# A change to a kernel

A Trainium2 kernel in raw Bass. Each change is traced through the code before it is run; then its result is given, and at the end why.

## The inputs

The reference program's inputs, by name, type and shape:

~~~text
x: float32 [1250, 1024]
src: int32 [20000]
dst: int32 [20000]
L0_gnn_W: float32 [1024, 1024]
L0_gnn_b: float32 [1024]
L0_ffn_gate_w: float32 [8, 1024]
L0_ffn_w1: float32 [512, 8, 1024]
L0_ffn_b1: float32 [8, 512]
L0_ffn_w2: float32 [1024, 8, 512]
L0_ffn_b2: float32 [8, 1024]
L1_gnn_W_self0: float32 [1024, 1024]
L1_gnn_W_neigh0: float32 [1024, 1024]
L1_gnn_b0: float32 [1024]
L1_gnn_W_self1: float32 [1024, 1024]
L1_gnn_W_neigh1: float32 [1024, 1024]
L1_gnn_b1: float32 [1024]
L1_ffn_w_gate: float32 [512, 1024]
L1_ffn_w_up: float32 [512, 1024]
L1_ffn_w_down: float32 [1024, 512]
~~~

## The kernel

This version passes the check below. Parts that the changes do not touch are left out, as marked.

~~~python
import math
from contextlib import ExitStack
import concourse.bass as bass
from concourse import mybir
P = 128
F32 = mybir.dt.float32
F16 = mybir.dt.float16
I32 = mybir.dt.int32
U32 = mybir.dt.uint32
ALU = mybir.AluOpType
ACT = mybir.ActivationFunctionType
AX_X = mybir.AxisListType.X
NODES, D = 1250, 1024
EDGES = 20000
NT = -(-NODES // P)
NP = NT * P
# ... lines 17 to 27 stand in the diff
HALF = 512
COLS = [(0, 512), (512, 512), (1024, 256)]
REAL = [(0, 512), (512, 512), (1024, NODES - 1024)]
EPS = 1e-5
MAGIC = 12582912.0
AS = 8.0
WS = 64.0
class Programs:
    def sync(self, program):
        self.sp = program
# ... lines 38 to 40 left out
        self.act = program
    def tensor(self, program):
# ... lines 43 to 49 stand in the diff
            return c.enter_context(nc.sbuf_tensor(name, shape, dt))
        held, cleared = [], []
        def sem(name):
            held.append(nc.alloc_semaphore(name, num=cleared.pop(0)) if cleared else nc.alloc_semaphore(name))
            return held[-1]
# ... lines 55 to 58 left out
        X = sb("X", [P, NT, D], F32)
        BIG = sb("BIG", [P, 61440], F16)
        N = BIG[:, 38912:59392].rearrange("p (j h d) -> p j h d", j=NT, h=2)
        B0 = BIG[:, 0:NT * NP].rearrange("p (t n) -> p t n", t=NT)
        B1 = sb("B1", [P, NT, NP], F16)
        ident = sb("ident", [P, P], F16)
        ident32 = sb("ident32", [P, P], F32)
        ones32 = sb("ones32", [P, P], F32)
        bn = sb("bn", [P, NT, 2, 6], F32)
        mv = sb("mv", [P, NT, 2], F32)
# ... lines 69 to 75 stand in the diff
        dinv_back = sb("dinv_back", [P, NT], F32)
        degi = sb("degi", [P, NT], F32)
# ... lines 78 to 82 left out
        base = sb("base", [P, NT, 2], F32)
# ... lines 84 to 105 left out
        def front():
            with ExitStack() as c:
# ... lines 108 to 110 left out
                xT = BIG[:, 33280:37376].rearrange("p (s h k n) -> p s h k n", s=2, h=2, k=KD)
                iota = BIG[:, 37376:38656]
# ... lines 113 to 136 stand in the diff
                earlier = sb("earlier", [P, P], F16, c)
                ones16 = sb("ones16_f", [P, P], F16, c)
# ... lines 139 to 153 left out
                pair = scratch(F32, 2, 2, 8)
                sel, total = (scratch(F16, NT, 8) for _ in range(2))
                slot = scratch(F32, NT, 2)
                most = scratch(F32, 1)
                assert room[0] <= 28672, room
# ... lines 159 to 172 stand in the diff
                names = "h_ok h_out g_hi g_lo filled summed bank_free stats2 moments2 root2 m32_ok m_hi m_lo m_turned f_hi f_lo"
                (h_ok, h_out, g_hi, g_lo, filled, summed, bank_free, stats2, moments2, root2, m32_ok, m_hi, m_lo, m_turned, f_hi,
                 f_lo) = (sem(n) for n in names.split())
                names = "blank gate_in gate_ok routes_ok logits_ok route_a route_b neg_ok exp_ok sel_ok ranked counts_ok placed passes_ok e_hi e_lo summed_sel base_ok slots_ok sums_ok shares_ok logits_out ranks_out"
                (blank, gate_in, gate_ok, routes_ok, logits_ok, route_a, route_b, neg_ok, exp_ok, sel_ok, ranked, counts_ok, placed, passes_ok,
                 e_hi, e_lo, summed_sel, base_ok, slots_ok, sums_ok, shares_ok, logits_out, ranks_out) = (sem(f"f_{n}") for n in names.split())
                ring_in = [sem(f"ring_in{r}") for r in range(3)]
                w_in = [sem(f"w_in{r}_l0") for r in range(4)]
# ... lines 181 to 185 left out
                def logit_ps(j):
                    return ps[:, 7, 16 * j:16 * j + 16]
                def rank_ps(j):
                    return ps[:, 4, 8 * j:8 * j + 8]
                counts_ps = ps[:, 4, 80:88]
                block = Programs()
                @block.sync
# ... lines 193 to 198 stand in the diff
                        r = P if j < NT - 1 else LAST
                        sp.dma_start(X[0:r, at, :], x[j * P:j * P + r, :]).then_inc(x_in[j], 16)
# ... lines 201 to 210 left out
                    for r in range(3):
                        sp.dma_start(xs[7 * r * P:7 * (r + 1) * P, :].rearrange("(r p) d -> p r d", p=P),
                                     m32.unsqueeze(1).to_broadcast([P, 7, D])).then_inc(filled, 16)
# ... lines 214 to 219 left out
                    sp.wait_ge(hot_used, LEAST * NT)
# ... lines 221 to 226 stand in the diff
                        if j == NT - 1:
                            sp.wait_ge(x_pad, 1)
                        rows_in(j, j)
                    sp.wait_ge(h_ok, 2 * NT)
                    sp.dma_start(gate32, gate.rearrange("(k p) e -> p k e", p=P)).then_inc(gate_in, 16)
# ... lines 232 to 236 left out
                    for s in range(MR):
# ... lines 238 to 257 stand in the diff
                    pool.memset(earlier[:, :], 1.0).then_inc(routes_ok, 1)
                    pool.memset(live, 1.0).then_inc(routes_ok, 1)
                    pool.iota(spare.rearrange("p j i -> p (j i)"), [[P, 2 * NT]], base=8 * GROUP, channel_multiplier=1, allow_small_or_imprecise_dtypes=True).then_inc(routes_ok, 1)
                    pool.wait_ge(routes_ok, 5)
                    pool.affine_select(out=earlier[:, :], in_=earlier[:, :], compare_op=ALU.is_ge, fill=0.0,
                                       base=-1, pattern=[[1, P]], channel_multiplier=-1).then_inc(routes_ok, 1)
                    pool.affine_select(out=live, in_=live, compare_op=ALU.is_ge, fill=0.0,
                                       base=LAST - 1, pattern=[[0, 1]], channel_multiplier=-1).then_inc(routes_ok, 1)
# ... lines 266 to 294 left out
                def _(act):
# ... lines 296 to 298 left out
                    def norm(j):
                        act.wait_ge(root, 3 * j + 3)
                        if j:
                            act.wait_ge(lo_ok, j)
                        act.activation(n32, X[:, j % 5, :], ACT.Identity, bias=shift[:, j:j + 1], scale=rstd[:, j:j + 1]).then_inc(n32_ok, 1)
                        act.wait_ge(n32_ok, j + 1)
                        if j:
                            act.wait_ge(turned, j)
                        act.activation(n16[:, 0, :], n32, ACT.Copy).then_inc(hi_ok, 1)
                    def put(j):
                        act.wait_ge(turned, j + 1)
                        for h in range(2):
# ... lines 311 to 320 stand in the diff
                    for k in range(2, KD):
                        weight_hi(k)
# ... lines 323 to 335 stand in the diff
                            act.wait_ge(h_ok, 2 * NT)
                        act.activation(w1s[:, 2 * i:2 * i + 2, 0, :], ring[:, i % 3, :].rearrange("p (k f) -> p k f", k=2), ACT.Copy, scale=WS).then_inc(e_hi, 1)
# ... lines 338 to 389 left out
                def _(pe):
                    def turn(j):
# ... lines 392 to 394 left out
                        for h in range(2):
# ... lines 396 to 415 stand in the diff
                            if j == 0:
                                k, i3 = i // 6, i % 6
                                h, (a, b) = i3 // 3, ((0, 0), (1, 0), (0, 1))[i3 % 3]
                                if i3 == 0:
                                    pe.wait_ge(w_lo, k + 1)
                            else:
                                h, k, (a, b) = i // 24, i % 24 // 3, ((0, 0), (0, 1), (1, 0))[i % 3]
                                if i % 24 == 0:
                                    pe.wait_ge(h_out, 2 * j - 1 + h)
                            if i == 0:
                                pe.wait_ge(x_out, 2 * j + 2)
                            first, last = (i % 6 in (0, 3) and k == 0, i >= 45) if j == 0 else (i % 24 == 0, i % 24 == 23)
                            mm = pe.matmul(h_ps[:, h, :], xT[:, j % 2, a, k, :], w[:, k, b, h * HALF:(h + 1) * HALF],
                                           start=bool(first and (j or i % 3 == 0)), stop=False, skip_group_check=True)
                            if i == 47:
                                mm.then_inc(h_ok, 2 if j == 0 else 1)
# ... lines 432 to 450 stand in the diff
                                    count(RING, False).then_inc(more_used, 1)
# ... lines 452 to 468 stand in the diff
                    def turn_hi(j):
# ... lines 470 to 472 left out
                        for k in range(KD):
                            mm = pe.transpose(m_ps[0][:, k * P:(k + 1) * P], m16[j % MR][:, 0, k * P:(k + 1) * P], ident[:, :])
# ... lines 475 to 494 left out
                    def ranks(j):
# ... lines 496 to 502 left out
                        if j:
# ... lines 504 to 510 stand in the diff
                        for n in range(3):
# ... lines 512 to 548 left out
                def _(dve):
                    def moment(j):
                        dve.wait_ge(x_in[j], 16)
                        moments_of(dve, j, j, stats, moments, X[:, j % 5, :])
                    def split(j):
                        dve.wait_ge(hi_ok, j + 1)
                        dve.tensor_tensor(n16[:, 1, :], n32, n16[:, 0, :], ALU.subtract).then_inc(lo_ok, 1)
                    def weight_lo(k):
                        dve.wait_ge(w_hi, k + 1)
                        dve.scalar_tensor_tensor(w[:, k, 1, :], w_stage[:, k, :], WS, w[:, k, 0, :], ALU.mult, ALU.subtract).then_inc(w_lo, 1)
                    def leave(j, h):
                        if j == 0 and h == 0:
                            dve.wait_ge(b_in, 16)
# ... lines 562 to 660 stand in the diff
                            if s >= RING:
# ... lines 662 to 677 stand in the diff
                    def expert_lo(i):
                        dve.wait_ge(e_hi, i + 1)
                        dve.scalar_tensor_tensor(w1s[:, 2 * i:2 * i + 2, 1, :], ring[:, i % 3, :].rearrange("p (k f) -> p k f", k=2), WS,
                                                 w1s[:, 2 * i:2 * i + 2, 0, :], ALU.mult, ALU.subtract).then_inc(e_lo, 1)
# ... lines 682 to 712 left out
                    def choose(j):
                        at = 4 * j
# ... lines 715 to 736 left out
                    def settle(j):
                        at = 4 * j
# ... lines 739 to 821 left out
        def experts(front_):
            with ExitStack() as c:
# ... lines 824 to 826 left out
                W = [w_set(28672, 20480), w_set(0, 8192)]
# ... lines 828 to 837 left out
                ps = c.enter_context(nc.psum_tensor("ps_e", [P, 8, HALF], F32))
# ... lines 839 to 841 left out
                flat = ps.rearrange("p b n -> p (b n)")
# ... lines 843 to 868 left out
                def _(sp):
# ... lines 870 to 882 left out
                    def rows_in():
                        for i in range(3):
                            at, n = UNITS[i]
# ... lines 886 to 941 left out
                def _(act):
                    def split(q, q0):
                        act.wait_ge(w_in[q % 4], 16 * ((q - q0) // 4 + 1))
                        part, src = place(q, 0)
                        act.activation(part, src, ACT.Copy, scale=WS).then_inc(w_hi, 1)
                    def put(e, i):
                        act.wait_ge(x_turned, 3 * e + i + 1)
                        at, n = UNITS[i]
                        act.activation(xT[:, e % 2, 0, :, at:at + n], x_ps(0, e, i).rearrange("p (k n) -> p k n", k=KD), ACT.Copy).then_inc(x_hi, 1)
                    def hidden(m):
                        e, f, some = min(m // 4, 7), m % 4, columns(m)
# ... lines 953 to 1104 left out
                    def split(q, q0):
                        dve.wait_ge(w_hi, q - q0 + 1)
                        hi_, src = place(q, 0)
                        lo_, src = place(q, 1)
                        dve.scalar_tensor_tensor(lo_, src, WS, hi_, ALU.mult, ALU.subtract).then_inc(w_lo, 1)
# ... lines 1110 to 1212 left out
        def tail(experts_):
            with ExitStack() as c:
# ... lines 1215 to 1358 left out
                def _(act):
# ... lines 1360 to 1371 left out
                    def norm(j):
                        act.wait_ge(root, 3 * j + 3)
                        if j >= 2:
                            act.wait_ge(lo_ok, j - 1)
                        act.activation(n32[:, j % 2, :], X[:, j, :], ACT.Identity, bias=shift[:, j:j + 1], scale=rstd[:, j:j + 1]).then_inc(n32_ok, 1)
                        act.dma_start(xres[j * P:(j + 1) * P, :], X[:, j, :]).then_inc(x_st[j % 4], 16)
                        act.wait_ge(n32_ok, j + 1)
                        if j >= 2:
                            act.wait_ge(turned, 2 * j - 2)
                        act.activation(n16[:, j % 2, 0, :], n32[:, j % 2, :], ACT.Copy).then_inc(hi_ok, 1)
# ... lines 1382 to 1455 left out
                def _(pe):
# ... lines 1457 to 1494 left out
                    for i in range(8):
# ... lines 1496 to 1498 left out
                        at = slice((i % 4) * P, (i % 4 + 1) * P)
# ... lines 1500 to 1598 left out
                def _(dve):
                    def merge(j):
# ... lines 1601 to 1607 left out
                        moments_of(dve, j, j, stats, moments, X[:, j, :])
                    def lo(n):
                        q, k = 2 + n // 8, n % 8
                        dve.wait_ge(w_hi, n + 1)
                        dve.scalar_tensor_tensor(halves[:, q % 3, k, 1, :], stage[:, n % 4, :], WS, halves[:, q % 3, k, 0, :], ALU.mult, ALU.subtract).then_inc(w_lo, 1)
                    def first_lo(j):
# ... lines 1614 to 1623 stand in the diff
                    for j in range(NT + 2):
                        if 0 < j < NT - 1:
                            merge(j + 1)
                        if j < NT:
                            dve.wait_ge(hi_ok, j + 1)
                            dve.tensor_tensor(n16[:, j % 2, 1, :], n32[:, j % 2, :], n16[:, j % 2, 0, :], ALU.subtract).then_inc(lo_ok, 1)
# ... lines 1630 to 1769 left out
def kernel(**inputs):
    import numpy as np
# ... lines 1772 to 1774 left out
    def chunks(e):
# ... lines 1776 to 1781 stand in the diff
        "gate": np.asarray(inputs["L0_ffn_gate_w"]).T,
        "w1": np.asarray(inputs["L0_ffn_w1"]).transpose(1, 2, 0).reshape(8 * D, HALF),
        "b1": np.asarray(inputs["L0_ffn_b1"]).reshape(8, 4, P).transpose(2, 1, 0),
        "w2": np.asarray(inputs["L0_ffn_w2"]).transpose(1, 2, 0).reshape(8 * HALF, D),
        "b2": inputs["L0_ffn_b2"],
        "s0": inputs["L1_gnn_W_self0"], "n0": inputs["L1_gnn_W_neigh0"], "c0": np.asarray(inputs["L1_gnn_b0"]).reshape(KD, P).T,
# ... lines 1788 to 1793 stand in the diff
    out = nc.dram_tensor("out", (NODES, D), F32, kind="ExternalOutput").ap()
    gnn_ffn_kernel(nc, **aps, out=out)
    r = run(nc, [laid], core_ids=[0])
    return r.results[0]["out"]
~~~

## The check

Each version is built for the chip and then run in the instruction-level simulator with its race detector on. The run must end, and the outputs must be finite and agree with the reference within bounds. A version can fail by a data race, a semaphore race, a deadlock, NaN or inf, wrong values, a read of memory that it has not written, or a refusal by the build. The simulator fills memory that was never written with NaN and refuses most reads of bytes that still belong to an earlier tile.

## Change 1, to the kernel above

~~~diff
--- before.py
+++ after.py
@@ -17,11 +17,13 @@
 LAST = NODES - (NT - 1) * P
 CH = -(-EDGES // P)
 KD = D // P
-LEAST = 8
+LEAST = 4
 RING = 5
 MR = 6
 CHP = CH + LEAST + 1
-HOT = NP + 64
+LOW = 384
+HOT = LOW + P
+CM = 2 * P
 NOWHERE = 2047
 UNITS = [(0, 128), (128, 128), (256, 80)]
 GROUP = 336
@@ -43,7 +45,7 @@
         self.pe = program
     def vector(self, program):
         self.dve = program
-def gnn_ffn_kernel(nc, x, src, dst, l0_w, l0_b, gate, w1, b1, w2, b2, s0, n0, c0, s1, n1, c1, wg, wu, wd, out):
+def gnn_ffn_kernel(nc, x, src, dst, l0_w, l0_b, gate, w1, b1, w2, b2, s0, n0, c0, s1, n1, c1, wg, wu, wd, dst_rows, out):
     ctx = ExitStack()
     with ctx:
         def sb(name, shape, dt, c=ctx):
@@ -69,7 +71,7 @@
         rstd = sb("rstd", [P, NT], F32)
         shift = sb("shift", [P, NT], F32)
         minus_half = sb("minus_half", [P, NT], F32)
-        indeg = sb("indeg", [P, NT], F32)
+        indeg = sb("indeg", [P, 2, NT], F32)
         outdeg = sb("outdeg", [P, NT], F32)
         dinv = sb("dinv", [P, NT], F32)
         dinv8 = sb("dinv8", [P, NT], F32)
@@ -113,24 +115,35 @@
                 h32 = BIG[:, 40960:61440].bitcast(F32).rearrange("p (j d) -> p j d", j=NT)
                 w_stage = BIG[:, 40960:57344].bitcast(F32).rearrange("p (k d) -> p k d", k=KD)
                 edges_i = BIG[:, 0:4 * CHP].bitcast(I32).rearrange("p (a c) -> p a c", a=2)
-                member = BIG[:, 1024:1024 + 20 * CH].rearrange("p (t a c) -> p t a c", t=NT, a=2)
-                pick = BIG[0:NT, 4608:4608 + 8 * CH].bitcast(F32).rearrange("p (e a c) -> p e a c", e=2, a=2)
+                raw = BIG[:, 1024:1024 + 4 * CHP].bitcast(F32).rearrange("p (a c) -> p a c", a=2)
+                block_i = BIG[:, 2048:2560].bitcast(I32).rearrange("p (b e) -> p b e", b=2)
+                block_f = BIG[:, 2560:3072].bitcast(F32).rearrange("p (b e) -> p b e", b=2)
+                least = BIG[:, 3072:3076].bitcast(F32)
+                largest = BIG[:, 3076:3080].bitcast(F32)
+                first_of = BIG[:, 3080:3160].bitcast(F32)
+                last_of = BIG[:, 3160:3240].bitcast(F32)
+                below = BIG[:, 3240:3400].bitcast(F32).rearrange("p (b g) -> p b g", b=2)
+                holds = BIG[:, 3400:3480].rearrange("p (b t a) -> p b t a", b=2, a=4)
+                pick = BIG[0:NT, 3584:3584 + 16 * CH].bitcast(F32).rearrange("p (e a c) -> p e a c", e=2, a=4)
                 chunk_lo = BIG[:, 6144:6144 + 2 * CH].bitcast(F32)
                 chunk_hi = BIG[:, 7168:7168 + 2 * CH].bitcast(F32)
-                group = BIG[:, 8192:8192 + 2 * CH].bitcast(F32)
+                group = BIG[:, 8192:8192 + 2 * CHP].bitcast(F32)
+                src_tile = BIG[:, 8704:8704 + 2 * CHP].bitcast(F32)
+                src_part = BIG[:, 9216:9216 + 2 * CHP].bitcast(F32)
+                offset = BIG[:, 9728:9728 + 2 * CHP].bitcast(F32)
                 m32 = BIG[:, 59392:61440].bitcast(F32)
                 m16 = [BIG[:, at:at + 2048].rearrange("p (h d) -> p h d", h=2) for at in (12800, 14848, 16896, 18944, 20992, 36864)]
                 feat = BIG[:, 23040:27136].rearrange("p (s h k n) -> p s h k n", s=2, h=2, k=KD)
                 w1s = BIG[:, 28672:36864].rearrange("p (k h f) -> p k h f", k=KD, h=2)
-                hot = [X[:, 5:NT, :].rearrange("p j d -> p (j d)").bitcast(F16)[:, i * HOT:(i + 1) * HOT] for i in range(7)]
-                more_hot = sb("more_hot", [P, 2 * RING - 5, HOT], F16, c)
-                hot += [more_hot[:, i, :] for i in range(2 * RING - 5)]
+                hot = [X[:, 5 + i, :].bitcast(F16).rearrange("p (a n) -> p a n", a=4) for i in range(RING)]
+                more_hot = sb("more_hot", [P, 6144], F16, c)
+                hot.append(more_hot[:, 0:4 * HOT].rearrange("p (a n) -> p a n", a=4))
+                counts = more_hot[:, 4 * HOT:4 * HOT + 4 * LOW]
                 edges = sb("edges", [P, 2, CHP], F32, c)
-                band = sb("band", [P, 20], F16, c)
-                span = sb("span", [NT, 2, 2], F32, c)
-                turns = sb("turns", [NT, 2], F32, c)
-                span_i = sb("span_i", [NT, 2], I32, c)
-                ring = more_hot.rearrange("p r n -> p (r n)")[:, 0:6144].bitcast(F32).rearrange("p (r n) -> p r n", r=3)
+                span = sb("span", [NT, 2, 4], F32, c)
+                turns = sb("turns", [NT, 4], F32, c)
+                span_i = sb("span_i", [NT, 4], I32, c)
+                ring = more_hot[:, 0:6144].bitcast(F32).rearrange("p (r n) -> p r n", r=3)
                 bias = sb("bias_l0", [P, D], F32, c)
                 gate16 = sb("gate16", [P, KD, 2, 8], F16, c)
                 which = sb("which", [P, 8], F32, c)
@@ -159,14 +172,16 @@
                 degs = BIG[:, 38656:38656 + 2 * NT * NT].bitcast(F32).rearrange("p (t j) -> p t j", t=NT)
                 ps = c.enter_context(nc.psum_tensor("ps_l0", [P, 8, HALF], F32))
                 flat = ps.rearrange("p b n -> p (b n)")
-                cnt = flat[:, 0:NP]
+                cnt = flat[:, 0:4 * LOW]
                 x_ps = [ps[:, 3, :].bitcast(F16), ps[:, 4, :].bitcast(F16)]
                 h_ps = ps[:, 5:7, :]
                 m_ps = [ps[:, 5, :].bitcast(F16), ps[:, 6, :].bitcast(F16)]
-                there = ps[0:NT, 7, 0:2 * CH]
-                flip = ps[:, 7, :].bitcast(F16)[:, 0:5 * P]
-                names = "e_in b_in x_pad consts edges_f member_ok there_ok picked span_ok hot_ok hot_used more more_used cnt_free"
-                (e_in, b_in, x_pad, consts, edges_f, member_ok, there_ok, picked, span_ok, hot_ok, hot_used, more, more_used, cnt_free) = (sem(n) for n in names.split())
+                there = flat[0:NT, 6 * HALF:8 * HALF].rearrange("p (a c) -> p a c", a=4)
+                flip = ps[:, 7, :].bitcast(F16)
+                def pieces(a):
+                    return [(0, LOW, a * HALF)] if a < 3 else [(i * P, P, i * HALF + LOW) for i in range(3)]
+                names = "e_in b_in x_pad consts edges_f member_ok there_ok picked span_ok hot_ok hot_used more more_used cnt_free cm_in numbers rows_ok raw_ok split_ok"
+                (e_in, b_in, x_pad, consts, edges_f, member_ok, there_ok, picked, span_ok, hot_ok, hot_used, more, more_used, cnt_free, cm_in, numbers, rows_ok, raw_ok, split_ok) = (sem(n) for n in names.split())
                 names = "flipped flip_out deg_part own_ok deg_ok dinv_ok stats moments root n32_ok hi_ok lo_ok turned x_out w_hi w_lo"
                 (flipped, flip_out, deg_part, own_ok, deg_ok, dinv_ok, stats, moments, root, n32_ok, hi_ok, lo_ok, turned, x_out, w_hi,
                  w_lo) = (sem(n) for n in names.split())
@@ -193,6 +208,7 @@
                 def _(sp):
                     def weights(r):
                         sp.dma_start(w_stage[:, 2 * r:2 * r + 2, :], l0_w[r * 2 * P:(r + 1) * 2 * P, :].rearrange("(k p) d -> p k d", p=P)).then_inc(w_in[r], 16)
+                    sp.dma_start(block_i, dst_rows).then_inc(cm_in, 16)
                     sp.dma_start(edges_i[:, 0, :], src).then_inc(e_in, 16)
                     sp.dma_start(edges_i[:, 1, :], dst).then_inc(e_in, 16)
                     def rows_in(j, at):
@@ -221,6 +237,7 @@
                     def expert_rows(i):
                         sp.dma_start(ring[:, i % 3, :].rearrange("p (k f) -> p k f", k=2),
                                      w1[i * 2 * P:(i + 1) * 2 * P, :].rearrange("(k p) f -> p k f", p=P)).then_inc(ring_in[i % 3], 16)
+                    sp.wait_ge(flipped, 4 * NT - 2)
                     for i in range(3):
                         expert_rows(i)
                     for j in range(5, NT):
@@ -238,20 +255,30 @@
                         sp.wait_ge(stored[s], 16 * ((NT - 1 - s) // MR + 1))
                 @block.gpsimd
                 def _(pool):
-                    pool.iota(iota, [[1, NP]], base=0, channel_multiplier=0, allow_small_or_imprecise_dtypes=True).then_inc(more_used, 1)
-                    pool.memset(band[:, :], 0.0).then_inc(consts, 1)
-                    pool.iota(chunk_lo, [[1, CH]], base=-CH, channel_multiplier=0, allow_small_or_imprecise_dtypes=True).then_inc(consts, 1)
-                    pool.iota(chunk_hi, [[1, CH]], base=1, channel_multiplier=0, allow_small_or_imprecise_dtypes=True).then_inc(consts, 1)
+                    pool.memset(ident[:, :], 0.0).then_inc(consts, 1)
+                    pool.iota(first_of, [[32, 4 * NT]], base=0, channel_multiplier=0, allow_small_or_imprecise_dtypes=True).then_inc(consts, 1)
+                    pool.iota(last_of, [[32, 4 * NT]], base=31, channel_multiplier=0, allow_small_or_imprecise_dtypes=True).then_inc(consts, 1)
                     pool.wait_ge(consts, 1)
-                    pool.memset(band[:, 10:11], 1.0).then_inc(consts, 1)
-                    pool.memset(minus_half[:, :], -0.5).then_inc(consts, 1)
-                    pool.memset(ident[:, :], 0.0).then_inc(consts, 1)
-                    pool.memset(ident32[:, :], 0.0).then_inc(consts, 1)
-                    pool.memset(ones32[:, :], 1.0).then_inc(consts, 1)
-                    pool.wait_ge(consts, 8)
-                    for m in (ident, ident32):
-                        pool.affine_select(out=m[:, :], in_=m[:, :], compare_op=ALU.not_equal, fill=1.0,
-                                           base=0, pattern=[[-1, P]], channel_multiplier=1).then_inc(consts, 1)
+                    pool.affine_select(out=ident[:, :], in_=ident[:, :], compare_op=ALU.not_equal, fill=1.0,
+                                       base=0, pattern=[[-1, P]], channel_multiplier=1).then_inc(consts, 1)
+                    pool.iota(chunk_lo, [[1, CH]], base=-CH, channel_multiplier=0, allow_small_or_imprecise_dtypes=True).then_inc(numbers, 1)
+                    pool.iota(chunk_hi, [[1, CH]], base=1, channel_multiplier=0, allow_small_or_imprecise_dtypes=True).then_inc(numbers, 1)
+                    pool.iota(iota[:, 0:LOW], [[1, LOW]], base=0, channel_multiplier=0, allow_small_or_imprecise_dtypes=True).then_inc(more_used, 1)
+                    pool.wait_ge(raw_ok, 1)
+                    pool.tensor_scalar(src_tile, raw[:, 0, :], -63.5, 1 / 128, ALU.add, ALU.mult).then_inc(split_ok, 1)
+                    pool.tensor_scalar(src_part, raw[:, 0, :], -255.5, 1 / 512, ALU.add, ALU.mult).then_inc(split_ok, 1)
+                    pool.wait_ge(split_ok, 1)
+                    pool.tensor_scalar(src_tile, src_tile, MAGIC, MAGIC, ALU.add, ALU.subtract).then_inc(split_ok, 1)
+                    pool.wait_ge(split_ok, 2)
+                    pool.tensor_scalar(src_part, src_part, MAGIC, MAGIC, ALU.add, ALU.subtract).then_inc(split_ok, 1)
+                    pool.wait_ge(split_ok, 4)
+                    pool.tensor_tensor(offset, src_tile, src_part, ALU.subtract).then_inc(split_ok, 1)
+                    pool.memset(minus_half[:, :], -0.5).then_inc(numbers, 1)
+                    pool.memset(ident32[:, :], 0.0).then_inc(numbers, 1)
+                    pool.memset(ones32[:, :], 1.0).then_inc(numbers, 1)
+                    pool.wait_ge(numbers, 5)
+                    pool.affine_select(out=ident32[:, :], in_=ident32[:, :], compare_op=ALU.not_equal, fill=1.0,
+                                       base=0, pattern=[[-1, P]], channel_multiplier=1).then_inc(numbers, 1)
                     pool.memset(m32, 0.0).then_inc(blank, 1)
                     pool.iota(which[:, :], [[1, 8]], base=0, channel_multiplier=0, allow_small_or_imprecise_dtypes=True).then_inc(routes_ok, 1)
                     pool.memset(ones16[:, :], 1.0).then_inc(routes_ok, 1)
@@ -311,10 +338,17 @@
                             act.activation(xT[:, j % 2, h, :, :].rearrange("p k n -> p (k n)"), x_ps[h], ACT.Copy).then_inc(x_out, 1)
                     def counted(t):
                         act.wait_ge(hot_used, LEAST * (t + 1))
-                        act.activation(B0[:, t, :], cnt, ACT.Copy, accum_out=indeg[:, t:t + 1]).then_inc(cnt_free, 1)
-                    def flip_back(t, r):
-                        act.wait_ge(flipped, 2 * t + r + 1)
-                        act.activation(B1[:, 5 * r:5 * r + 5, t * P:(t + 1) * P], flip.rearrange("p (j n) -> p j n", j=5), ACT.Copy).then_inc(flip_out, 1)
+                        if t:
+                            act.wait_ge(flipped, 4 * t - 2)
+                        act.activation(counts, cnt, ACT.Copy).then_inc(cnt_free, 1)
+                    def flip_back(t, s):
+                        act.wait_ge(flipped, 4 * t + s + 1)
+                        if s < 2:
+                            act.activation(B1[:, :, t * P + 64 * s:t * P + 64 * s + 64].rearrange("p j (a r) -> p a j r", a=2),
+                                           flip[:, 0:6 * P].rearrange("p (a j r) -> p a j r", a=2, r=32)[:, :, 0:NT, :], ACT.Copy).then_inc(flip_out, 1)
+                        else:
+                            act.activation(B0[:, t, (s - 2) * 5 * P:(s - 1) * 5 * P], flip[:, 0:5 * P], ACT.Copy,
+                                           accum_out=indeg[:, s - 2, t:t + 1]).then_inc(flip_out, 1)
                     weight_hi(0)
                     weight_hi(1)
                     norm(0)
@@ -323,13 +357,17 @@
                     put(0)
                     for t in range(1, NT):
                         counted(t - 1)
+                        if t >= 2:
+                            flip_back(t - 2, 3)
+                        norm(t)
                         flip_back(t - 1, 0)
-                        norm(t)
                         flip_back(t - 1, 1)
                         put(t)
+                        flip_back(t - 1, 2)
                     counted(NT - 1)
-                    flip_back(NT - 1, 0)
-                    flip_back(NT - 1, 1)
+                    flip_back(NT - 2, 3)
+                    for s in range(4):
+                        flip_back(NT - 1, s)
                     def expert_hi(i):
                         act.wait_ge(ring_in[i % 3], 16 * (i // 3 + 1))
                         if i == 0:
@@ -396,20 +434,25 @@
                             for k in range(KD):
                                 mm = pe.transpose(x_ps[h][:, k * P:(k + 1) * P], n16[:, h, k * P:(k + 1) * P], ident[:, :])
                         mm.then_inc(turned, 1)
-                    def count(pair, start):
-                        for c_, wd_ in COLS:
-                            for a in range(2):
-                                one = hot[2 * pair + a]
-                                mm = pe.matmul(cnt[64 * a:64 * a + 64, c_:c_ + wd_], one[:, NP:HOT], one[:, c_:c_ + wd_], start=start, stop=False,
-                                               skip_group_check=True, tile_position=(0, 64 * a))
+                    def count(slot, start):
+                        for a in range(4):
+                            for c_, wd_, at in pieces(a):
+                                mm = pe.matmul(cnt[:, at:at + wd_], hot[slot][:, a, LOW:HOT], hot[slot][:, a, c_:c_ + wd_], start=start and a < 3,
+                                               stop=False, skip_group_check=True)
                         return mm
-                    def flips(t, r):
-                        if r == 0:
+                    def flips(t, s):
+                        if s == 0:
                             pe.wait_ge(cnt_free, t + 1)
-                        if t or r:
-                            pe.wait_ge(flip_out, 2 * t + r)
-                        for j in range(5):
-                            mm = pe.transpose(flip[:, j * P:(j + 1) * P], B0[:, t, (5 * r + j) * P:(5 * r + j + 1) * P], ident[:, :])
+                        if t or s:
+                            pe.wait_ge(flip_out, 4 * t + s)
+                        if s < 2:
+                            for a in range(2 * s, 2 * s + 2):
+                                for i in range(3):
+                                    at = a * HALF + i * P if a < 3 else i * HALF + LOW
+                                    mm = pe.transpose(flip[:, (3 * (a - 2 * s) + i) * P:(3 * (a - 2 * s) + i + 1) * P], counts[:, at:at + P], ident[:, :])
+                        else:
+                            for j in range(5):
+                                mm = pe.transpose(flip[:, j * P:(j + 1) * P], B1[:, 5 * (s - 2) + j, t * P:(t + 1) * P], ident[:, :])
                         mm.then_inc(flipped, 1)
                     def linear(j, some):
                         for i in some:
@@ -432,19 +475,20 @@
                             elif i == 23 and j:
                                 mm.then_inc(h_ok, 1)
                     pe.wait_ge(consts, 4)
-                    for a in range(2):
-                        for t in range(NT):
-                            pe.wait_ge(member_ok, NT * a + t + 1)
-                            mm = pe.matmul(there[:, a * CH:(a + 1) * CH], band[:, 10 - t:20 - t], member[:, t, a, :], start=(t == 0), stop=(t == NT - 1))
+                    pe.wait_ge(rows_ok, 2)
+                    for a in range(4):
+                        for b in range(2):
+                            mm = pe.matmul(there[:, a, b * P:(b + 1) * P], holds[:, b, :, a], ident[:, :], start=True, stop=True)
                     mm.then_inc(there_ok, 1)
-                    pe.wait_ge(consts, 10)
                     pe.wait_ge(span_ok, 1)
                     done = 0
                     for t in range(NT):
                         n = pe.value_load(span_i[t:t + 1, 0:1], min_val=1, max_val=CH)
-                        if t:
-                            pe.wait_ge(cnt_free, t)
                         for u in range(LEAST):
+                            if t:
+                                linear(t - 1, range(12 * u, 12 * u + 12))
+                                if u == 0:
+                                    pe.wait_ge(cnt_free, t)
                             if u == LEAST - 1:
                                 with pe.Fori(done, done + n) as turn_:
                                     pe.wait_ge(more, turn_ + 1)
@@ -452,17 +496,19 @@
                                 done = pe.snap(done + n)
                             pe.wait_ge(hot_ok, LEAST * t + u + 1)
                             count((LEAST * t + u) % RING, u == 0).then_inc(hot_used, 1)
-                            if t and u % 2:
-                                linear(t - 1, range(6 * u - 6, 6 * u + 6))
-                            if t and u in (1, 3):
-                                flips(t - 1, u // 2)
-                            if u == 6:
+                            if t:
+                                flips(t - 1, u)
+                            if u == (1 if t else 2):
                                 turn(t)
-                    linear(NT - 1, range(0, 6))
+                    linear(NT - 1, range(0, 12))
                     flips(NT - 1, 0)
-                    linear(NT - 1, range(6, 18))
+                    linear(NT - 1, range(12, 18))
                     flips(NT - 1, 1)
-                    linear(NT - 1, range(18, 48))
+                    linear(NT - 1, range(18, 24))
+                    flips(NT - 1, 2)
+                    linear(NT - 1, range(24, 30))
+                    flips(NT - 1, 3)
+                    linear(NT - 1, range(30, 48))
                     def product(n, h, m, a):
                         return pe.matmul(sum_ps(2 * n + h), B0[:, m, n * P:(n + 1) * P], N[:, m, a, h * HALF:(h + 1) * HALF],
                                          start=(m == 0 and a == 0), stop=(m == NT - 1 and a == 1))
@@ -504,7 +550,7 @@
                             mm = pe.matmul(rank_ps(j), ones16[:, :], total[:, j - 1, :], start=False, stop=True)
                         mm.then_inc(ranked, 1)
                     pe.wait_ge(cnt_free, NT)
-                    pe.wait_ge(flip_out, 2 * NT)
+                    pe.wait_ge(flip_out, 4 * NT)
                     pe.wait_ge(own_ok, NT)
                     for m in range(NT):
                         pe.wait_ge(g_lo, m + 1)
@@ -562,99 +608,127 @@
                         cols = slice(h * HALF, (h + 1) * HALF)
                         dve.wait_ge(h_ok, 2 * j + 1 + h)
                         dve.scalar_tensor_tensor(h32[:, j, cols], h_ps[:, h, :], 1 / (AS * WS), bias[:, cols], ALU.mult, ALU.add).then_inc(h_out, 1)
-                    def degree(t, r):
-                        dve.wait_ge(flip_out, 2 * t + r + 1)
-                        dve.tensor_reduce(degs[:, t, 5 * r:5 * r + 5], B1[:, 5 * r:5 * r + 5, t * P:(t + 1) * P], AX_X, ALU.add).then_inc(deg_part, 1)
+                    def degree(t):
+                        dve.wait_ge(flip_out, 4 * t + 2)
+                        for r in range(2):
+                            dve.tensor_reduce(degs[:, t, 5 * r:5 * r + 5], B1[:, 5 * r:5 * r + 5, t * P:(t + 1) * P], AX_X, ALU.add).then_inc(deg_part, 1)
                     def own(t):
-                        dve.wait_ge(flipped, 2 * t + 2)
+                        dve.wait_ge(flip_out, 4 * t + 4)
                         o = B0[:, t, t * P:(t + 1) * P]
                         dve.tensor_tensor(o, o, ident[:, :], ALU.add).then_inc(own_ok, 1)
-                    def edge(pair, t, at):
-                        for a in range(2):
-                            one, k = hot[2 * pair + a], bass.ds(at[a], 1)
-                            dve.tensor_scalar(one[:, NP:HOT], iota[:, t * P + 64 * a:t * P + 64 * a + 64], edges[:, 1, k], None, ALU.is_equal)
-                            ins = dve.tensor_scalar(one[:, 0:NP], iota, edges[:, 0, k], None, ALU.is_equal)
+                    def edge(slot, t, at):
+                        for a in range(4):
+                            one, k = hot[slot][:, a, :], bass.ds(at[a], 1)
+                            dve.tensor_scalar(one[:, LOW:HOT], iota[:, 0:P], edges[:, 1, k], -float(P * (4 * t + a)), ALU.subtract, ALU.is_equal)
+                            ins = dve.tensor_scalar(one[:, 0:LOW], iota[:, 0:LOW], edges[:, 0, k], None, ALU.is_equal)
                         return ins
                     def extras(t, u):
                         if t == 0:
-                            if u == 1:
+                            if u == 0:
                                 moment(0)
-                            if u == 4:
+                            if u == 2:
                                 split(0)
-                            if u >= 5:
-                                weight_lo(u - 5)
+                            if u == 3:
+                                weight_lo(0)
+                                weight_lo(1)
+                                moment(1)
+                                weight_lo(2)
                             return
-                        if t == 1:
-                            if u < 5:
-                                weight_lo(u + 3)
-                            if u == 2:
-                                moment(1)
-                            if u == 6:
-                                split(1)
-                        else:
-                            if u == 0:
-                                moment(t)
-                            if u == 2:
+                        if u == 0:
+                            if t >= 2:
                                 if t == 2:
                                     leave(0, 0)
                                 leave(t - 2, 1)
-                            if u == 5:
-                                split(t)
-                            if u == 6:
+                                own(t - 2)
+                            else:
+                                weight_lo(3)
+                        if u == 1:
+                            if t == 1:
+                                weight_lo(4)
+                            split(t)
+                            if t == 1:
+                                weight_lo(5)
+                        if u == 2:
+                            if t >= 2:
                                 leave(t - 1, 0)
-                        if u == 5:
-                            degree(t - 1, 0)
-                        if u == 7:
-                            degree(t - 1, 1)
-                            own(t - 1)
+                            else:
+                                weight_lo(6)
+                                weight_lo(7)
+                            degree(t - 1)
+                        if u == 3 and t + 1 < NT:
+                            moment(t + 1)
+                    dve.wait_ge(cm_in, 16)
+                    dve.tensor_copy(block_f, block_i).then_inc(picked, 1)
+                    dve.wait_ge(picked, 1)
+                    dve.tensor_reduce(least, block_f, AX_X, ALU.min).then_inc(picked, 1)
+                    dve.tensor_reduce(largest, block_f, AX_X, ALU.max).then_inc(picked, 1)
+                    dve.wait_ge(consts, 3)
+                    dve.wait_ge(picked, 3)
+                    for b in range(2):
+                        dve.tensor_scalar(below[:, b, :], first_of, largest[:, b:b + 1], None, ALU.is_le).then_inc(picked, 1)
+                    for b in range(2):
+                        dve.wait_ge(picked, 4 + b)
+                        dve.scalar_tensor_tensor(holds[:, b, :, :].rearrange("p t a -> p (t a)"), last_of, least[:, b:b + 1], below[:, b, :],
+                                                 ALU.is_ge, ALU.mult).then_inc(rows_ok, 1)
                     dve.wait_ge(e_in, 32)
-                    dve.tensor_copy(edges[:, :, :], edges_i).then_inc(edges_f, 1)
+                    dve.tensor_copy(raw, edges_i).then_inc(raw_ok, 1)
+                    dve.wait_ge(there_ok, 1)
+                    dve.wait_ge(numbers, 2)
+                    some = there[:, :, 0:CH]
+                    for e, number in enumerate((chunk_lo, chunk_hi)):
+                        dve.tensor_tensor(pick[:, e, :, :], some, number[0:NT, :].unsqueeze(1).to_broadcast([NT, 4, CH]), ALU.mult).then_inc(picked, 1)
+                    dve.wait_ge(picked, 6)
+                    dve.tensor_reduce(span[:, 0, :], pick[:, 0, :, :], AX_X, ALU.min).then_inc(picked, 1)
+                    dve.wait_ge(picked, 7)
+                    dve.tensor_reduce(span[:, 1, :], pick[:, 1, :, :], AX_X, ALU.max).then_inc(picked, 1)
+                    dve.wait_ge(picked, 8)
+                    dve.tensor_scalar(span[:, 0, :], span[:, 0, :], float(CH), float(CH - 1), ALU.add, ALU.min).then_inc(picked, 1)
+                    dve.wait_ge(picked, 10)
+                    dve.scalar_tensor_tensor(span[:, 1, :], span[:, 0, :], -1.0, span[:, 1, :], ALU.mult, ALU.add).then_inc(picked, 1)
+                    dve.wait_ge(picked, 11)
+                    dve.tensor_reduce(turns[:, 0:1], span[:, 1, :], AX_X, ALU.max).then_inc(picked, 1)
+                    dve.wait_ge(picked, 12)
+                    dve.tensor_scalar(turns[:, 0:1], turns[:, 0:1], -float(LEAST), 1.0, ALU.add, ALU.max).then_inc(picked, 1)
+                    dve.wait_ge(picked, 13)
+                    dve.tensor_scalar(turns[:, 3:4], turns[:, 0:1], -1.0, float(CHP - LEAST), ALU.mult, ALU.add).then_inc(picked, 1)
+                    dve.wait_ge(picked, 14)
+                    dve.tensor_scalar(span[:, 0, :], span[:, 0, :], turns[:, 3:4], None, ALU.min).then_inc(picked, 1)
+                    dve.wait_ge(picked, 15)
+                    dve.scalar_tensor_tensor(turns[:, 1:2], turns[:, 0:1], 256.0, span[:, 0, 1:2], ALU.mult, ALU.add).then_inc(picked, 1)
+                    dve.scalar_tensor_tensor(turns[:, 2:3], span[:, 0, 3:4], 256.0, span[:, 0, 2:3], ALU.mult, ALU.add).then_inc(picked, 1)
+                    dve.wait_ge(picked, 16)
+                    dve.scalar_tensor_tensor(turns[:, 1:2], turns[:, 1:2], 256.0, span[:, 0, 0:1], ALU.mult, ALU.add).then_inc(picked, 1)
+                    dve.wait_ge(picked, 18)
+                    dve.tensor_copy(span_i[:, :], turns[:, :]).then_inc(span_ok, 1)
+                    dve.wait_ge(raw_ok, 1)
+                    dve.tensor_scalar(group, raw[:, 1, :], -15.5, 1 / 32, ALU.add, ALU.mult).then_inc(edges_f, 1)
                     dve.wait_ge(edges_f, 1)
-                    dve.tensor_scalar(group, edges[:, 1, 0:CH], -31.5, 1 / 64, ALU.add, ALU.mult).then_inc(edges_f, 1)
-                    dve.wait_ge(edges_f, 2)
                     dve.tensor_scalar(group, group, MAGIC, MAGIC, ALU.add, ALU.subtract).then_inc(edges_f, 1)
-                    dve.wait_ge(edges_f, 3)
-                    for a in range(2):
-                        for t in range(NT):
-                            dve.tensor_scalar(member[:, t, a, :], group, float(2 * t + a), None, ALU.is_equal).then_inc(member_ok, 1)
-                    dve.wait_ge(there_ok, 1)
-                    dve.wait_ge(consts, 3)
-                    both = there.rearrange("p (a c) -> p a c", a=2)
-                    for e, number in enumerate((chunk_lo, chunk_hi)):
-                        dve.scalar_tensor_tensor(pick[:, e, :, :], both, 0.0, number[0:NT, :].unsqueeze(1).to_broadcast([NT, 2, CH]),
-                                                 ALU.is_gt, ALU.mult).then_inc(picked, 1)
-                    dve.wait_ge(picked, 2)
-                    dve.tensor_reduce(span[:, 0, :], pick[:, 0, :, :], AX_X, ALU.min).then_inc(picked, 1)
-                    dve.tensor_reduce(span[:, 1, :], pick[:, 1, :, :], AX_X, ALU.max).then_inc(picked, 1)
-                    dve.wait_ge(picked, 4)
-                    dve.tensor_scalar(span[:, 0, :], span[:, 0, :], float(CH), float(CH - 1), ALU.add, ALU.min).then_inc(picked, 1)
-                    dve.wait_ge(picked, 5)
-                    dve.scalar_tensor_tensor(span[:, 1, :], span[:, 0, :], -1.0, span[:, 1, :], ALU.mult, ALU.add).then_inc(picked, 1)
-                    dve.wait_ge(picked, 6)
-                    dve.tensor_reduce(turns[:, 0:1], span[:, 1, :], AX_X, ALU.max).then_inc(picked, 1)
-                    dve.wait_ge(picked, 7)
-                    dve.tensor_scalar(turns[:, 0:1], turns[:, 0:1], -float(LEAST), 1.0, ALU.add, ALU.max).then_inc(picked, 1)
-                    dve.wait_ge(picked, 8)
-                    dve.scalar_tensor_tensor(turns[:, 1:2], turns[:, 0:1], 256.0, span[:, 0, 1:2], ALU.mult, ALU.add).then_inc(picked, 1)
-                    dve.wait_ge(picked, 9)
-                    dve.scalar_tensor_tensor(turns[:, 1:2], turns[:, 1:2], 256.0, span[:, 0, 0:1], ALU.mult, ALU.add).then_inc(picked, 1)
-                    dve.wait_ge(picked, 10)
-                    dve.tensor_copy(span_i[:, :], turns[:, :]).then_inc(span_ok, 1)
+                    dve.wait_ge(split_ok, 5)
+                    dve.scalar_tensor_tensor(edges[:, 0, :], offset, -128.0, raw[:, 0, :], ALU.mult, ALU.add).then_inc(edges_f, 1)
+                    dve.scalar_tensor_tensor(edges[:, 1, :], src_tile, 32.0, raw[:, 1, :], ALU.mult, ALU.add).then_inc(edges_f, 1)
+                    dve.wait_ge(edges_f, 4)
+                    dve.scalar_tensor_tensor(edges[:, 1, :], src_part, -128.0, edges[:, 1, :], ALU.mult, ALU.add).then_inc(edges_f, 1)
+                    dve.wait_ge(edges_f, 5)
+                    dve.scalar_tensor_tensor(edges[:, 1, :], group, 96.0, edges[:, 1, :], ALU.mult, ALU.add).then_inc(edges_f, 1)
                     dve.wait_ge(span_ok, 1)
+                    dve.wait_ge(edges_f, 6)
                     done = 0
                     for t in range(NT):
+                        within = lambda v, a, b: nc.s_assert_within(dve.snap(v), a, b, skip_runtime_bounds_check_because="three numbers in one word")
                         packed = dve.value_load(span_i[t:t + 1, 1:2], min_val=0, max_val=(CH * 256 + CH) * 256 + CH)
-                        within = lambda v, a, b: nc.s_assert_within(dve.snap(v), a, b, skip_runtime_bounds_check_because="three numbers in one word")
-                        lo = [within(packed & 255, 0, CH - 1), within((packed >> 8) & 255, 0, CH - 1)]
+                        others = dve.value_load(span_i[t:t + 1, 2:3], min_val=0, max_val=CH * 256 + CH)
+                        lo = [within(packed & 255, 0, CH - 1), within((packed >> 8) & 255, 0, CH - 1),
+                              within(others & 255, 0, CH - 1), within(others >> 8, 0, CH - 1)]
                         n = within(packed >> 16, 1, CH)
                         for u in range(LEAST):
                             s = LEAST * t + u
                             if u == LEAST - 1:
-                                back = [dve.snap(lo[a] + LEAST - done) for a in range(2)]
+                                back = [dve.snap(lo[a] + LEAST - done) for a in range(4)]
                                 with dve.Fori(done, done + n) as turn_:
                                     at = [nc.s_assert_within(dve.snap(turn_ + back[a]), 0, CHP - 1,
                                                              skip_runtime_bounds_check_because="the turns of a tile go on from its first chunks")
-                                          for a in range(2)]
+                                          for a in range(4)]
                                     dve.wait_ge(more_used, turn_ + 1)
                                     edge(RING, t, at).then_inc(more, 1)
                                 done = dve.snap(done + n)
@@ -662,16 +736,16 @@
                                 dve.wait_ge(hot_used, s - RING + 1)
                             if s == 0:
                                 dve.wait_ge(more_used, 1)
-                            edge(s % RING, t, [lo[a] + u for a in range(2)]).then_inc(hot_ok, 1)
+                            edge(s % RING, t, [lo[a] + u for a in range(4)]).then_inc(hot_ok, 1)
                             extras(t, u)
                     leave(NT - 2, 1)
-                    for r in range(2):
-                        degree(NT - 1, r)
-                    own(NT - 1)
+                    own(NT - 2)
+                    degree(NT - 1)
                     dve.wait_ge(deg_part, 2 * NT)
                     dve.tensor_reduce(outdeg[:, :], degs.rearrange("p t j -> p j t"), AX_X, ALU.add).then_inc(deg_ok, 1)
                     dve.wait_ge(deg_ok, 1)
                     dve.tensor_scalar(dinv[:, :], outdeg[:, :], 1.0, None, ALU.add).then_inc(deg_ok, 1)
+                    own(NT - 1)
                     dve.wait_ge(dinv_ok, 1)
                     dve.tensor_scalar(dinv8[:, :], dinv[:, :], AS, None, ALU.mult).then_inc(dinv_ok, 1)
                     dve.tensor_scalar(dinv_back[:, :], dinv[:, :], 1 / AS, None, ALU.mult).then_inc(dinv_ok, 1)
@@ -1614,10 +1688,12 @@
                         b = 4 + 2 * (j % 2)
                         dve.wait_ge(g0_hi, j + 1)
                         dve.scalar_tensor_tensor(G0[:, j, 1, :], flat[:, b * HALF:b * HALF + D], 1 / WS, G0[:, j, 0, :], ALU.mult, ALU.subtract).then_inc(g0_lo, 1)
-                    dve.tensor_scalar(degi[:, :], indeg[:, :], 1.0, None, ALU.max).then_inc(degree_ok, 1)
+                    dve.tensor_tensor(degi[:, :], indeg[:, 0, :], indeg[:, 1, :], ALU.add).then_inc(degree_ok, 1)
                     dve.wait_ge(degree_ok, 1)
+                    dve.tensor_scalar(degi[:, :], degi[:, :], 1.0, None, ALU.max).then_inc(degree_ok, 1)
+                    dve.wait_ge(degree_ok, 2)
                     dve.reciprocal(degi[:, :], degi[:, :]).then_inc(degree_ok, 1)
-                    dve.wait_ge(degree_ok, 2)
+                    dve.wait_ge(degree_ok, 3)
                     dve.tensor_scalar(degi8[:, :], degi[:, :], 1 / AS, None, ALU.mult).then_inc(degree_ok, 1)
                     merge(0)
                     experts_.ends["leaves"]()
@@ -1776,6 +1852,10 @@
         padded = np.full(CHP * P, NOWHERE, e.dtype)
         padded[:EDGES] = e
         return padded.reshape(CHP, P).T
+    def rows_of(e):
+        padded = np.full(CM * P, NOWHERE, e.dtype)
+        padded[:EDGES] = e
+        return padded.reshape(2, P, P).transpose(1, 0, 2)
     laid = {
         "x": inputs["x"], "src": chunks(np.asarray(inputs["src"])), "dst": chunks(np.asarray(inputs["dst"])),
         "l0_w": np.asarray(inputs["L0_gnn_W"]).T, "l0_b": inputs["L0_gnn_b"],
@@ -1788,6 +1868,7 @@
         "s1": inputs["L1_gnn_W_self1"], "n1": inputs["L1_gnn_W_neigh1"], "c1": inputs["L1_gnn_b1"],
         "wg": np.asarray(inputs["L1_ffn_w_gate"]).T, "wu": np.asarray(inputs["L1_ffn_w_up"]).T,
         "wd": np.asarray(inputs["L1_ffn_w_down"]).T,
+        "dst_rows": rows_of(np.asarray(inputs["dst"])),
     }
     laid = {k: np.ascontiguousarray(v) for k, v in laid.items()}
     aps = {k: nc.dram_tensor(k, v.shape, mybir.dt.from_np(v.dtype), kind="ExternalInput").ap() for k, v in laid.items()}
~~~

### Trace

1. The hunks in order.
   - Constants: LEAST is 4, LOW 384, HOT 512, CM 256, so CHP = 157+5 = 162.
   - `indeg` gains a half axis.
   - New views lie in BIG[0:10052]; `hot` has six slots; `counts` lies in `more_hot`; `span`/`turns` are wider.
   - PSUM: `cnt` is banks 0–2, `there` banks 6–7, `flip` bank 7. Five semaphores are new.
   - SP loads `block_i` and waits on `flipped`.
   - Pool rebuilds the constants and splits src.
   - ACT has `counted` and four `flip_back` per tile.
   - PE has new `count`, `flips`, `there` and interleave.
   - DVE has new preparation, `edge`, `extras`.
   - The tail adds the `indeg` halves; the host adds `dst_rows`.

2. Do the new BIG views overlap while live? In F16 elements: edges_i 0–648, raw 1024–1672, block_i 2048–2560, block_f to 3072, least/largest to 3080, first_of/last_of to 3240, below to 3400, holds to 3480, pick 3584–6096, chunk_lo 6144–6458, chunk_hi 7168–7482, group 8192–8516, then src_tile, src_part and offset ending at 10052. They are disjoint. All lie under B0, whose first write is `flip_back(0,2)`. That follows `hot_ok`, hence `dve.wait_ge(edges_f, 6)` and `span_ok`, so every reader is done.

3. Chunk ranges. `rows_of` puts chunk b*128+p in `block_i[p,b,:]`, the same 128 edges as column c of `chunks`. A chunk holds 32-node group g if first_of ≤ largest and last_of ≥ least, which never misses an edge even for unsorted dst. `there[:, a, b*P:...]` = holds[:, b, :, a].T @ ident is [10,128]. Each matmul starts and stops alone, so clearing bits in a shared bank loses no data.

4. `picked` by hand: copy 1, least 2, largest 3, below 4 and 5, picks 6 and 7, reductions 8 and 9, span0 10, span1 11, turns0 12 and 13, turns3 14, clamp 15, turns1/turns2 16 and 17, turns1 18. Each wait names the producer it needs; `wait_ge(picked, 8)` needs only span0, and 10 covers span1. The holds increment `rows_ok`, for which PE waits 2.

5. Could a column pass 161? turns0 = max(count−3, 1), and lo ≤ 158−n. The loop reads lo+4 to lo+3+n ≤ 161 = CHP−1. The plain turns read lo to lo+3. Lowering lo keeps coverage, because the run then ends at column 161. Packing stays below 2^24 (154*65536 is about 10.1 million), so the fp32 is exact.

6. Index arithmetic. src_tile = floor(src/128), src_part = floor(src/512); edges0 = src%128 + 128*part, in 0..383. edges1 = dst%32 + 32*(tile%4) + 128*(dst//32). For dst 100, src 700: tile 5, part 1, edges0 = 60+128 = 188, edges1 = 4+32+384 = 420, which is group 3, row 36. `edge` tests iota − edges1 == −128*(4t+a), which gives row 36 at a = 3. The pad 2047 gives edges0 = 511 and group 63, so nothing matches.

7. Is the src split ordered? Pool's `split_ok` reaches 1 and 2 for the scaled values, 3 and 4 for the rounded ones, 5 for `offset`; the waits 1, 2, 4 stand between. DVE issues `edges_f` 1 and 2 (group), waits 5, then issues 3, 4, 5, 6, with waits on `edges_f` 4, 5 and 6. The Trainium skill warns that one Pool instruction does not bar the next across cores; here each read has a wait and the same partitions.

8. PSUM counting. For a = 0, 1, 2, `start` clears banks 0, 1, 2 and writes columns 0–383. For a = 3 the three 128-column pieces go to offset 384 of each bank without start. Their bits were just cleared, so they overwrite at u = 0 and add later. That is the legal idiom of the Trainium skill's PSUM page: one first_mm per bank, then disjoint columns.

9. Transposes. A `counts` block (a,i) turned gives columns 32q+r, so the view (a, j = 4i+q, r) has 12 j, of which 10 are kept; it uses 768 of 1024 F16 columns. B1 receives dst = 64s+32a+r. Turning B1's blocks gives B0[dst, t, src], with 640 columns per half and `accum_out` per half. `own` now waits `flip_out` 4t+4, after both the accumulation and the B0 write. The tail adds the halves with waits 1, 2, 3.

10. Is `counts` overwritten too early? `counted(t)` waits `flipped` 4t−2, which is `flips(t-1,1)`, the last reader. `counts` is more_hot[2048:3584]; slot 5 is 0–2048. SP refills all of it as `ring` after `flipped` 38 = `flips(9,1)`, on PE behind all slot-5 matmuls.

11. Deadlock over the four-step interleave? For t = 5, PE at u = 0 runs linear(4,0..12), which needs `h_out` 7 = leave(3,0), done at tile 4 u = 2. It then needs `cnt_free` 5 from `counted(4)`, which needs `hot_used` 20 and `flipped` 14, both past. DVE at u = 0 waits in own(3) for `flip_out` 16. ACT gives it straight after counted(4), and `flips(3,3)` ran at tile 4 u = 3. At u = 1, `flips(4,1)` needs `flip_back(4,0)`, after norm(5), whose moment ran at tile 4 u = 3. split(5) comes after the u = 1 edge, so PE is fed. degree(4) at u = 2 needs only `flips(4,1)`.

12. First tiles: turn(0) at u = 2 follows split(0) on DVE, behind an edge already issued. Tile 1 needs w_lo 2, 4, 6, 8 at u = 0..3; DVE gives 3 in tile 0, then the fourth, the sixth, the eighth in time. linear(1) needs `h_out` 1 at tile 2, which leave(0,0) gives at u = 0 on h_ok 2.

13. Last tile: ACT runs counted(9), flip_back(8,3), then four more. linear(9) at i = 24 needs `h_out` 18 = leave(8,1), issued before own(8). `flips(9,2)` needs 38 and degree(9) reads at 38. No cycle shows.

14. Removed wait: PE no longer has `consts` 10, which covered ident32 and ones32. `ident` is covered by `consts` 4. No printed wait names `numbers` 6; the PE use of ones32 stands in left-out lines. The old DVE waited only `consts` 3, before minus_half was set, so `root` seems to come from Pool after these memsets, and `lo_ok` to PE would carry the order. The lines that would settle it are unseen.

15. Operands: the pointer scalars are F32 [P,1], no DVE instruction has two PSUM inputs, and the ACT views have three free dims. More_hot shrinks from 6720 to 6144 elements, so space is no concern.

16. No fault was found. The riskiest new access is ACT's rewrite of `counts` against PE's transposes, closed by `act.wait_ge(flipped, 4 * t - 2)`; the residual doubt is the dropped wait for ones32. The forecast is a pass.

Verdict before the run: it passes the check (chance of passing: 77 in 100).

### Result

The version passed the check. It also gave the right result on a Trainium2 chip.

## Why change 1 passed

A near version failed with a data race:

~~~text
RaceCondition: Single-core race (core 0)
READ(span) without proper synchronization with prior op WRITE(span) which is DVE instruction #11, but this READ is only synchronized with DVE instructions through #10.
Prior Instruction I-13287 : DVE TensorReduce wait:S[picked]>=6 out=[dt.float32@span_set:[[8, 10], [1, 4]]] in=[dt.float32@BIG_set+1792:[[30720, 10], [157, 4], [1, 157]]] op=AluOpType.min axis=AxisListType.X  update:S[picked]++1
[cut]
~~~

From that version to this one:

~~~diff
--- before.py
+++ after.py
@@ -682,21 +682,22 @@
                     dve.wait_ge(picked, 7)
                     dve.tensor_reduce(span[:, 1, :], pick[:, 1, :, :], AX_X, ALU.max).then_inc(picked, 1)
+                    dve.wait_ge(picked, 8)
                     dve.tensor_scalar(span[:, 0, :], span[:, 0, :], float(CH), float(CH - 1), ALU.add, ALU.min).then_inc(picked, 1)
-                    dve.wait_ge(picked, 9)
+                    dve.wait_ge(picked, 10)
                     dve.scalar_tensor_tensor(span[:, 1, :], span[:, 0, :], -1.0, span[:, 1, :], ALU.mult, ALU.add).then_inc(picked, 1)
-                    dve.wait_ge(picked, 10)
+                    dve.wait_ge(picked, 11)
                     dve.tensor_reduce(turns[:, 0:1], span[:, 1, :], AX_X, ALU.max).then_inc(picked, 1)
-                    dve.wait_ge(picked, 11)
+                    dve.wait_ge(picked, 12)
                     dve.tensor_scalar(turns[:, 0:1], turns[:, 0:1], -float(LEAST), 1.0, ALU.add, ALU.max).then_inc(picked, 1)
-                    dve.wait_ge(picked, 12)
+                    dve.wait_ge(picked, 13)
                     dve.tensor_scalar(turns[:, 3:4], turns[:, 0:1], -1.0, float(CHP - LEAST), ALU.mult, ALU.add).then_inc(picked, 1)
-                    dve.wait_ge(picked, 13)
+                    dve.wait_ge(picked, 14)
                     dve.tensor_scalar(span[:, 0, :], span[:, 0, :], turns[:, 3:4], None, ALU.min).then_inc(picked, 1)
-                    dve.wait_ge(picked, 14)
+                    dve.wait_ge(picked, 15)
                     dve.scalar_tensor_tensor(turns[:, 1:2], turns[:, 0:1], 256.0, span[:, 0, 1:2], ALU.mult, ALU.add).then_inc(picked, 1)
                     dve.scalar_tensor_tensor(turns[:, 2:3], span[:, 0, 3:4], 256.0, span[:, 0, 2:3], ALU.mult, ALU.add).then_inc(picked, 1)
-                    dve.wait_ge(picked, 15)
+                    dve.wait_ge(picked, 16)
                     dve.scalar_tensor_tensor(turns[:, 1:2], turns[:, 1:2], 256.0, span[:, 0, 0:1], ALU.mult, ALU.add).then_inc(picked, 1)
-                    dve.wait_ge(picked, 17)
+                    dve.wait_ge(picked, 18)
                     dve.tensor_copy(span_i[:, :], turns[:, :]).then_inc(span_ok, 1)
                     dve.wait_ge(raw_ok, 1)
~~~

The place where it could most easily break is the chain of small Vector reductions counted by `picked`. Each result is read by an operation close behind it, so each wait must name the count of its last producer. Two `below` operations take 4 and 5, the `pick` products 6 and 7, the min reduction 8, the max 9, the clamp 10. `dve.wait_ge(picked, 8)` therefore orders the min reduction before the `tensor_scalar` that reads `span[:, 0, :]`. Later waits 10 to 16 and 18 also cover their producers.

The near version lacked that wait and set each later one 1 lower. Its last wait before the `tensor_scalar` was 7, the second `pick` product, the tenth Vector instruction. The message names the writer, the `TensorReduce` with `ALU.min`, as #11, and says the read is covered "only ... through #10". The printed part does not name the reader, but the code leaves only that `tensor_scalar`: a reader behind the next wait, 9, would be covered through the max reduction, #12.

The deciding rule comes from the message and agrees with the Trainium skill's Vector page: queue order alone does not make a same-engine read-after-write safe. That page also measured one intervening Vector operation as enough, and the max reduction stands between here, so the page does not predict harm on the chip from this pair, and the near version's run there is not shown. The lowered wait 9 left the clamp's adjacent reader uncovered; not run.

The trace in hindsight. Step 4 decided it: it recounts `picked` from 1 to 18 and matches every wait, including `wait_ge(picked, 8)` for the min reduction, exactly the wait the near version lacked. Step 5 has a false formula: `turns[:, 0:1]` adds `-float(LEAST)`, which is -4, so turns0 = max(count−4, 1), at most 153 and not 154; its column bound rests on n alone and stands, and the packing is still below 2^24. The named riskiest access, ACT's rewrite of `counts`, is closed by `act.wait_ge(flipped, 4 * t - 2)`: 4t−2 is `flips(t-1,1)`, the last reader. Step 14 rested on left-out lines: no printed wait names `numbers` 6, and its order for `ones32` was a guess. The pass shows that no race was found there in the simulator; the chip run gave the right result.

To carry over. When instructions are added to a chain of small dependent Vector operations that share one counting semaphore, recount every increment from the first and check that each wait reaches the last producer its reader uses, same-engine pairs included.
